# A change to a kernel

A Trainium2 kernel in raw Bass. Each change is traced through the code before it is run; then its result is given, and at the end why.

## The inputs

The reference program's inputs, by name, type and shape:

~~~text
x: float32 [4, 256, 128, 128]
L0_conv_conv1_w: float32 [256, 256]
L0_conv_bn1_s: float32 [256]
L0_conv_bn1_b: float32 [256]
L0_conv_q_w: float32 [32, 256]
L0_conv_q_b: float32 [32]
L0_conv_k_w: float32 [32, 256]
L0_conv_k_b: float32 [32]
L0_conv_v_w: float32 [256, 256]
L0_conv_v_b: float32 [256]
L0_conv_att_gamma: float32 []
L0_conv_bn2_s: float32 [256]
L0_conv_bn2_b: float32 [256]
L0_conv_conv2_w: float32 [256, 256]
L0_conv_bn3_s: float32 [256]
L0_conv_bn3_b: float32 [256]
~~~

## The kernel

This version passes the check below. Parts that the changes do not touch are left out, as marked.

~~~python
import concourse.bass as bass
from concourse import mybir
from contextlib import ExitStack
F32 = mybir.dt.float32
F32R = mybir.dt.float32r
F16 = mybir.dt.float16
ACT = mybir.ActivationFunctionType
ALU = mybir.AluOpType
AX = mybir.AxisListType
B, C, H, D = 4, 256, 128, 32
S = H // 2
N = S * S
P = 128
CH = C // P
IB = 512
NB = N // IB
IT = IB // P
JT = N // P
JC = N // IB
EU = IT * JC
BR = IB // S
UR = 8
DR = 8
PIECES = 4
VB = 2
VU = JT // VB
# ... lines 27 to 29 left out
DN, UP = 6, 5
FIRST_POOL = 2
def attention_block_kernel(nc, x, w1, s1, b1, wq, bq, wk, bk, wv, bv, gamma, s2, b2, w2, s3, b3,
                           ident_d, down_w, up_w, out):
    with ExitStack() as ctx:
# ... lines 35 to 38 left out
        def sem(name):
            return ctx.enter_context(nc.semaphore(name))
        xr = sb("xr", [P, NB, CH, BR, S])
# ... lines 42 to 52 left out
        win = sb("win", [P, 2, CH, BR + 2, S])
        xres = sb("xres", [P, 4, UR, H])
        xin = sb("xin", [P, 2, DR, H])
        rd = sb("rd", [P, UR // 2 + 1, S])
        rt = sb("rt", [P, UR // 2, 2, S])
        y2 = sb("y2", [P, UR, S])
        cd = sb("cd", [P, UR, S + 1])
        ct = sb("ct", [P, UR, S, 2])
# ... lines 61 to 68 left out
        uw = sb("uw", [P, S, 2])
# ... lines 70 to 87 left out
        par_ld, wts_ld = sem("par_ld"), sem("wts_ld")
        par_ok, wt_rdy, wt_ok, mem_ok, memv_ok = (sem(n) for n in ("par_ok", "wt_rdy", "wt_ok", "mem_ok", "memv_ok"))
        xin_ld = [sem(f"xin_ld{i}") for i in range(2)]
        xres_ld = [sem(f"xres_ld{i}") for i in range(4)]
        stored = [sem(f"stored{i}") for i in range(4)]
        down_p, down_v = sem("down_p"), sem("down_v")
        up_p, up_v = sem("up_p"), sem("up_v")
        up_added, up_relu = sem("up_added"), sem("up_relu")
        c1_rdy, c1_done = sem("c1_rdy"), sem("c1_done")
        qk_rdy, qk_hi, qk_done = sem("qk_rdy"), sem("qk_hi"), sem("qk_done")
        v_rdy, vh_rdy, v_done, vscale = sem("v_rdy"), sem("vh_rdy"), sem("v_done"), sem("vscale")
        amax_part, amax_rdy, bound_row, bound_one, bound_all = (
            sem(n) for n in ("amax_part", "amax_rdy", "bound_row", "bound_one", "bound_all"))
        qm_rdy, emx_rdy, emx_free, m_link, mt_rdy, m_rdy = (
            sem(n) for n in ("qm_rdy", "emx_rdy", "emx_free", "m_link", "mt_rdy", "m_rdy"))
        et_rdy, p_rdy, pl_rdy, pv_done = sem("et_rdy"), sem("p_rdy"), sem("pl_rdy"), sem("pv_done")
# ... lines 104 to 109 stand in the diff
            eng.wait_ge(s, value)
        def walk(eng, enter, block, leave, last_apart=False):
            def batch(b):
                enter(b)
                for n in range(3):
                    block(b, n, n)
                with eng.Fori(0, (NB - 4) // 2) as i:
                    block(b, i * 2 + 3, 3)
                    block(b, i * 2 + 4, 4)
                block(b, NB - 1, NB - 1)
                leave(b)
            batch(0)
            if last_apart:
                with eng.Fori(1, B - 1) as b:
                    batch(b)
                batch(B - 1)
            else:
                with eng.Fori(1, B) as b:
# ... lines 128 to 133 stand in the diff
                g = b * NB + n
                if isinstance(g, int) and g < back:
                    continue
# ... lines 137 to 147 stand in the diff
            return k % 2, (n * (2 * BR) + (k // 2) * UR)
        def dram_rows(t, b, half, row, rows):
            v = t[bass.ds(b, 1), half * P:(half + 1) * P, bass.ds(row, rows), :]
            return v.rearrange("o p r c -> (o p) r c")
        V_PIECES = PIECES - FIRST_POOL
        XRES_FIRST = NB * V_PIECES // 4
        POOL_FIRST = DN * NB * FIRST_POOL
        def down_count(b, d):
            return (b - 1) * (DN * NB * PIECES) + (POOL_FIRST + DN * d)
# ... lines 157 to 159 left out
        def _(sp):
# ... lines 161 to 164 left out
            for i, t in enumerate((bk, bk, bq, bq)):
                sp.dma_start(qkb[i * D:(i + 1) * D, :], t.unsqueeze(1)).then_inc(par_ld, 16)
# ... lines 167 to 169 left out
            sp.dma_start(uw[:], up_w.partition_broadcast(P)).then_inc(par_ld, 16)
# ... lines 171 to 188 left out
            def load_shortcut(j, u, b, n, k):
                half, row = piece_rows(n, k)
                s = xslot(j)
                uses = (u - s) // 4 if isinstance(u, int) else None
                at_least(sp, stored[s], (u - s) * 4 if uses is None else uses * 16)
                if isinstance(u, int) and u < 4:
                    sp.wait_ge(down_v, DN * NB * V_PIECES)
                sp.dma_start(xres[:, s], dram_rows(x, b, half, row, UR)).then_inc(xres_ld[s], 16)
            def enter(b):
                pass
            def blk(b, n, c):
                ups = {j: (u, ub, un, k) for j, u, ub, un, _, k in up_pieces(b, n, c)}
                for j in range(PIECES):
                    if not (isinstance(b, int) and b == B - 1):
                        i = n * PIECES + j
                        sp.wait_ge(down_p, down_count(b + 1, i - 1))
                        sp.dma_start(xin[:, j % 2], dram_rows(x, b + 1, j % 2, (n * 2 + j // 2) * DR, DR)).then_inc(
# ... lines 206 to 215 stand in the diff
        def down_piece(eng, ops, s, count, src, tmp, dst, first_small_row):
            pair = src.rearrange("p (r two) c -> p r two c", two=2)
            even, odd = pair[:, :, 0, :], pair[:, :, 1, :]
            rw = dw[:, bass.ds(first_small_row, DR // 2)].unsqueeze(2).broadcast_to([P, DR // 2, H])
            cw = dw[:, :].unsqueeze(1).broadcast_to([P, DR // 2, S])
            cols = even.rearrange("p r (c two) -> p r c two", two=2)
            ops.tensor_tensor(odd, odd, even, ALU.subtract).then_inc(s, 1)
            eng.wait_ge(s, count + 1)
            ops.tensor_tensor(odd, odd, rw, ALU.mult).then_inc(s, 1)
            eng.wait_ge(s, count + 2)
            ops.tensor_tensor(even, even, odd, ALU.add).then_inc(s, 1)
            eng.wait_ge(s, count + 3)
            ops.tensor_tensor(tmp, cols[:, :, :, 1], cols[:, :, :, 0], ALU.subtract).then_inc(s, 1)
            eng.wait_ge(s, count + 4)
# ... lines 230 to 235 stand in the diff
            ops.memset(ks[3 * D:P, :].bitcast(F32), 1.0).then_inc(mem_ok, 1)
            pool.wait_ge(mem_ok, 1)
            ops.memset(vh[:, :, C:C + 2], 1.0).then_inc(mem_ok, 1)
            pool.wait_ge(mem_ok, 2)
            ops.memset(ones[:], 1.0).then_inc(mem_ok, 1)
            pool.wait_ge(mem_ok, 3)
            ops.memset(cd[:], 0.0).then_inc(mem_ok, 1)
            pool.wait_ge(mem_ok, 4)
            pool.wait_ge(par_ld, 16 * N_PAR)
            for i in range(NB * FIRST_POOL):
                ck, j = divmod(i, FIRST_POOL)
                j += V_PIECES
                pool.wait_ge(xin_ld[i % 2], 16 * (i // 2 + 1))
# ... lines 249 to 289 stand in the diff
                        pool.wait_ge(xin_ld[j % 2], b * (16 * NB * PIECES // 2) + n * 32 + (16 * (fills + j // 2 + 1)))
                        small = (n * 2 + j // 2) * (DR // 2)
                        dst = xr[:, bass.ds(n, 1), j % 2, (j // 2) * (DR // 2):(j // 2 + 1) * (DR // 2), :]
                        down_piece(pool, ops, down_p, down_count(b + 1, i), xin[:, j % 2], dd[:],
                                   dst.rearrange("p o r c -> p (o r) c"), small)
# ... lines 295 to 304 stand in the diff
            def weights_of(s, t):
                act.wait_ge(et_rdy, s + 1)
                at_least(act, pv_done, s - 3)
                ops.activation(ph[:, t % 4, :], et[t % 2][:, :], ACT.Exp)
                at_least(act, pl_rdy, s - 1)
                ops.activation(pf[:, t % 2, :], et[t % 2][:, :], ACT.Exp).then_inc(p_rdy, 1)
            def relu_h(chunk, half):
                act.wait_ge(ot_done, chunk * 2 + (half + 1))
                ops.activation(hbuf[:, half, :], hbuf[:, half, :], ACT.Relu, bias=par[:, B2, half:half + 1],
                               scale=par[:, S2, half:half + 1]).then_inc(h_rdy, 1)
            def bn3(chunk, par_, half, first, last):
                act.wait_ge(cv_rdy, chunk * 2 + (half + 1))
                if half == 0:
                    at_least(act, up_p, (chunk - 1) * (UP * PIECES))
                    at_least(act, y_rdy, chunk * 2)
                new, old = win[:, par_, half], win[:, 1 - par_, half]
                cv = wrk[:, :].rearrange("p (r c) -> p r c", c=S)
                jobs = [(new[:, 0:1, :], cv[:, 0:1, :])] if first else [(old[:, BR + 1:BR + 2, :], cv[:, 0:1, :])]
                if last:
                    jobs.append((new[:, BR + 1:BR + 2, :], cv[:, BR - 1:BR, :]))
                if not first:
                    ops.copy(new[:, 0, :], old[:, BR, :])
# ... lines 327 to 338 stand in the diff
                u = 2 * ck + oh
                act.wait_ge(c1_rdy, b * (2 * NB) + (u + 1))
                ops.activation(a[:, oh, ck * IB:(ck + 1) * IB], acc[bank_of("conv1", u)][:, :], ACT.Relu,
                               bias=par[:, B1, oh:oh + 1], scale=par[:, S1, oh:oh + 1]).then_inc(c1_done, 1)
            def qk_high(b, ck):
                cs = slice(ck * IB, (ck + 1) * IB)
                act.wait_ge(qk_rdy, b * NB + (ck + 1))
                ps = acc[bank_of("qk", ck)]
# ... lines 347 to 350 left out
            def values_high(b, v):
# ... lines 352 to 354 left out
                ops.activation(vh[:, v * VB:(v + 1) * VB, 0:C], acc[bank_of("values", v)][:, :].rearrange("p (j c) -> p j c", c=C),
                               ACT.Copy, scale=vg[:, 2:3]).then_inc(vh_rdy, 1)
            def enter(b):
                at_least(act, ot_done, b * (2 * NB))
                for kind, i in A_SEQUENCE:
                    if kind == "conv1":
                        conv1_out(b, i // 2, i % 2)
                    elif kind == "qk":
# ... lines 363 to 367 left out
            def blk(b, n, c):
                g = held(act, b * NB + n)
                s0 = held(act, g * JT)
                ups = {j: (u, ub, un, k) for j, u, ub, un, _, k in up_pieces(b, n, c)}
                before = {}
# ... lines 373 to 392 stand in the diff
                            act.wait_ge(rl_rdy, g * IT + (it + 1))
                            ops.activation(osb[:, it, :], acc[it][:, 0:C], ACT.Copy, scale=rl[:, it:it + 1]).then_inc(acc_out, 1)
                    if t + AHEAD < JT or c < NB - 1:
                        weights_of(s0 + (t + AHEAD), (t + AHEAD) % JT)
            def leave(b):
# ... lines 398 to 413 stand in the diff
            ops.memset(qs[3 * D:P, :].bitcast(F32), 0.0).then_inc(memv_ok, 1)
            dve.wait_ge(par_ld, 16 * N_PAR)
            for i in (S1, S2, S3):
                ops.tensor_scalar(par[:, i, :], par[:, i, :], BN, None, ALU.mult)
            ops.tensor_scalar(par[:, BV, :], par[:, BV, :], gam[:, 0:1], None, ALU.mult).then_inc(par_ok, 1)
            dve.wait_ge(par_ok, 1)
            ops.tensor_tensor(par[:, BV, :], par[:, BV, :], par[:, S2, :], ALU.mult).then_inc(par_ok, 1)
            dve.wait_ge(par_ok, 2)
            ops.tensor_tensor(par[:, B2, :], par[:, B2, :], par[:, BV, :], ALU.add).then_inc(par_ok, 1)
            def transposed_weights():
                for i, dst in enumerate((w1t, wvt, w2t)):
# ... lines 425 to 427 left out
                for i in range(4):
                    last = ops.tensor_copy(wqk[:, :, i * D:(i + 1) * D],
                                           acc[3][:, 0:4 * D].rearrange("p (w h d) -> p w h d", w=2, h=CH)[:, i // 2])
                last.then_inc(wt_ok, 1)
                dve.wait_ge(wt_ok, 1)
                ops.scalar_tensor_tensor(wva[:], wvt[:], -1.0, wvt[:], ALU.mult, ALU.max).then_inc(wt_ok, 1)
# ... lines 434 to 443 left out
            def row_max(g, u, bank):
                dve.wait_ge(emx_rdy, g * EU + (u + 1))
                ops.reduce_max(mx[:, u % IT, u // IT:u // IT + 1], bank[:, :], AX.X).then_inc(emx_free, 1)
# ... lines 447 to 449 left out
            def shift(g):
# ... lines 451 to 453 left out
                ops.tensor_scalar(mn[:], m4[:], -1.0, LOG_P, ALU.mult, ALU.add).then_inc(m_link, 1)
# ... lines 455 to 457 left out
                ops.tensor_tensor(mhl[:, :, 1], mn[:], mhl[:, :, 0].bitcast(F32), ALU.subtract).then_inc(m_link, 1)
            def shift_rows(g, n):
                dve.wait_ge(mt_rdy, g + 1)
                ops.tensor_copy(qs[3 * D:3 * D + 2, bass.ds(n * IB, IB)], wrk[0:2, :]).then_inc(m_rdy, 1)
            def low_parts(s, t):
                dve.wait_ge(p_rdy, s + 1)
                at_least(dve, pv_done, s - 3)
                ops.tensor_tensor(pl[:, t % 4, :], pf[:, t % 2, :], ph[:, t % 4, :], ALU.subtract).then_inc(pl_rdy, 1)
            def copy_queries(n):
                ops.tensor_copy(qm[:, :], qs[0:3 * D, bass.ds(n * IB, IB)].bitcast(F32)).then_inc(qm_rdy, 1)
            def residual(chunk, n, half):
                dve.wait_ge(ot_rdy, chunk * 2 + (half + 1))
                at_least(dve, cv_rdy, chunk * 2)
# ... lines 471 to 486 stand in the diff
                dve.wait_ge(qk_hi, b * NB + (ck + 1))
                ps = acc[bank_of("qk", ck)]
                ops.tensor_copy(ks[2 * D:3 * D, cs], ks[0:D, cs].bitcast(F32))
                for t, r in ((ks, slice(D, 2 * D)), (qs, slice(2 * D, 3 * D))):
                    last = ops.scalar_tensor_tensor(t[r, cs], ps[r, :], qkb[r, :], t[r, cs].bitcast(F32), ALU.add, ALU.subtract)
                last.then_inc(qk_done, 1)
# ... lines 493 to 498 left out
            def values_low(b, v):
                dve.wait_ge(vh_rdy, b * VU + (v + 1))
                js = slice(v * VB, (v + 1) * VB)
                ops.scalar_tensor_tensor(vl[:, js, :], acc[bank_of("values", v)][:, :].rearrange("p (j c) -> p j c", c=C),
                                         vg[:, 2:3], vh[:, js, 0:C], ALU.mult, ALU.subtract).then_inc(v_done, 1)
            def enter(b):
                for kind, i in V_SEQUENCE:
                    if kind == "conv1":
                        if i % 2 == 0 and isinstance(b, int) and i // 2 + 2 < NB:
                            first_down(i // 2 + 2)
                    elif kind == "qk":
                        if i < NB - 1:
                            largest_a(b, i)
                        qk_low(b, i)
                    elif kind == "max":
                        row_max(b * NB, i, (emx, *et)[i % 3])
# ... lines 515 to 523 left out
                    elif kind == "scale":
# ... lines 525 to 528 left out
                        ops.tensor_scalar(vg[:, 3:4], vg[:, 0:1], gam[:, 0:1], 1.0 / V_TOP, ALU.mult, ALU.mult).then_inc(vscale, 1)
                        dve.wait_ge(vscale, b * 4 + 2)
                        ops.tensor_scalar(vg[:, 2:3], vg[:, 1:2], V_TOP, None, ALU.mult).then_inc(vscale, 1)
# ... lines 532 to 538 left out
            def row_sum(g, it):
                if it < IT - 1:
                    dve.wait_ge(acc_rdy, g * (IT - 1) + (it + 1))
                else:
                    dve.wait_ge(pv_done, g * JT + JT)
                ops.reciprocal(rl[:, it:it + 1], acc[it][:, C:C + 1]).then_inc(rl_rdy, 1)
            def blk(b, n, c):
                g = held(dve, b * NB + n)
                s0 = held(dve, g * JT)
                more = c < NB - 1
                ups = {j: u for j, u, _, _, _, _ in up_pieces(b, n, c)}
                if more:
                    copy_queries(n + 1)
                for t in range(JT):
# ... lines 553 to 556 left out
                    units = list(EMAX_AT[t]) if more else []
                    if units:
                        next_max(g + 1, units)
                    if t == JT - 1:
                        for it in range(IT):
                            row_sum(g, it)
                        dve.wait_ge(rl_rdy, g * IT + IT)
                        ops.tensor_scalar(osb[:, IT - 1, :], acc[IT - 1][:, 0:C], rl[:, IT - 1:IT], None,
                                          ALU.mult).then_inc(acc_out_v, 1)
                    if t + 2 < JT or more:
                        low_parts(s0 + (t + 2), (t + 2) % JT)
                    if units:
# ... lines 569 to 585 stand in the diff
            pe.wait_ge(wts_ld, 16 * 6)
            for i, nat in enumerate((osb[:, 0:2, :], osb[:, 2:4, :], hbuf[:, :, 0:C])):
                for h in range(CH):
                    for o in range(CH):
                        last = nc.tensor.transpose(acc[i][:, (h * CH + o) * P:(h * CH + o + 1) * P],
                                                   nat[:, o, h * P:(h + 1) * P], ident[:, :])
                last.then_inc(wt_rdy, 1)
            for i in range(2):
                for h in range(CH):
                    last = nc.tensor.transpose(acc[3][:, (i * CH + h) * D:(i * CH + h + 1) * D],
                                               hbuf[0:D, i, C + h * P:C + (h + 1) * P], ident[0:D, 0:D])
            last.then_inc(wt_rdy, 1)
# ... lines 598 to 600 left out
            def max_unit(g, u, bank, before):
                jc, it = divmod(u, IT)
# ... lines 603 to 607 left out
            def shift_transposes(g):
                pe.wait_ge(m_link, g * 4 + 4)
                for it in range(IT):
                    last = nc.tensor.transpose(wrk[0:2, it * P:(it + 1) * P], mhl[:, it, :].bitcast(F32), ident[:, :])
                last.then_inc(mt_rdy, 1)
# ... lines 613 to 616 left out
            def out_transposes(g, half):
                pe.wait_ge(acc_out, g * (IT - 1))
                pe.wait_ge(acc_out_v, g)
                if not half:
                    at_least(pe, y_rdy, g * 2 - 2)
                if half:
                    pe.wait_ge(ot_done, g * 2 - 1)
                for it in range(IT):
                    last = nc.tensor.transpose(wrk[:, it * P:(it + 1) * P], osb[:, it, half * P:(half + 1) * P], ident[:, :])
                last.then_inc(ot_rdy, 1)
            def conv2(chunk, half):
                pe.wait_ge(h_rdy, chunk * 2 + 2)
                if half:
                    pe.wait_ge(y_rdy, chunk * 2 + 1)
                for h in range(CH):
                    last = mm(wrk[:, :], w2t[:, h, half * P:(half + 1) * P], hbuf[:, h, :], start=h == 0, stop=h == CH - 1)
                last.then_inc(cv_rdy, 1)
            def conv1(b, ck, oh):
                if oh == 0:
                    if isinstance(b, int):
                        pe.wait_ge(down_v, DN * V_PIECES * (ck + 1))
                        pe.wait_ge(down_p, DN * FIRST_POOL * (ck + 1))
                    else:
                        pe.wait_ge(down_p, down_count(b, PIECES * (ck + 1)))
                for h in range(CH):
                    last = mm(acc[bank_of("conv1", 2 * ck + oh)][:, :], w1t[:, h, oh * P:(oh + 1) * P], xr[:, ck, h].rearrange("p r c -> p (r c)"),
                              start=h == 0, stop=h == CH - 1)
                last.then_inc(c1_rdy, 1)
            def qk(b, ck):
                pe.wait_ge(c1_done, b * (2 * NB) + (2 * ck + 2))
                for h in range(CH):
                    last = mm(acc[bank_of("qk", ck)][:, :], wqk[:, h, :], a[:, h, ck * IB:(ck + 1) * IB], start=h == 0,
                              stop=h == CH - 1)
                last.then_inc(qk_rdy, 1)
            def values(b, v):
                for jj in range(VB):
                    jt = v * VB + jj
                    for h in range(CH):
                        last = mm(acc[bank_of("values", v)][:, jj * C:(jj + 1) * C], a[:, h, jt * P:(jt + 1) * P], wvt[:, h, :],
                                  start=h == 0, stop=h == CH - 1)
                last.then_inc(v_rdy, 1)
            def bank_read(b, kind, i):
                p = RING.index((kind, i))
                if p < 4:
                    at_least(pe, acc_out, b * (NB * (IT - 1)))
                    at_least(pe, acc_out_v, b * NB)
                    return
                kind, i = RING[p - 4]
                done, per_batch = {"conv1": (c1_done, 2 * NB), "qk": (qk_done, NB), "values": (v_done, VU)}[kind]
                pe.wait_ge(done, b * per_batch + (i + 1))
            def enter(b):
                for kind, i in SEQUENCE:
                    if kind == "max":
                        if i % IT == 0:
                            pe.wait_ge(qk_done, b * NB + (i // IT + 1))
                        max_unit(b * NB, i, (emx, *et)[i % 3], i - 2)
                    elif kind == "bound_row":
                        pe.wait_ge(amax_rdy, b + 1)
                        at_least(pe, ot_done, b * (2 * NB))
                        for h in range(CH):
                            last = mm(wrk[0:1, 0:C], am1[:, h:h + 1], wva[:, h, :], start=h == 0, stop=h == CH - 1)
                        last.then_inc(bound_row, 1)
# ... lines 679 to 685 left out
                        if i == 0:
                            pe.wait_ge(m_rdy, b * NB + 1)
                        energies(b * (NB * JT) + i, i, 0)
                    elif kind in ("conv1", "qk", "values"):
                        bank_read(b, kind, i)
                        if kind == "conv1":
                            conv1(b, i // 2, i % 2)
                        elif kind == "qk":
                            qk(b, i)
                        else:
                            values(b, i)
            def blk(b, n, c):
# ... lines 698 to 703 stand in the diff
                    units = list(EMAX_AT[t]) if more else []
                    ahead = [u + AHEAD for u in steps if u + AHEAD < JT or more]
                    for it in range(IT):
                        if t == 0:
                            if c == 0:
                                pe.wait_ge(v_done, b * VU + (VU - IT + 1 + it))
                            elif it < IT - 1:
                                pe.wait_ge(acc_out, g * (IT - 1) + (it - 2))
                            else:
                                pe.wait_ge(acc_out_v, g)
                        pt = slice(it * P, (it + 1) * P)
                        for tt in steps:
                            mm(acc[it][:, 0:C + 1], ph[:, tt % 4, pt], vh[:, tt, 0:C + 1], start=tt == 0, stop=False)
                            mm(acc[it][:, 0:C], ph[:, tt % 4, pt], vl[:, tt, :], start=False, stop=False)
                            last = mm(acc[it][:, 0:C + 1], pl[:, tt % 4, pt], vh[:, tt, 0:C + 1], start=False, stop=tt == JT - 1)
                        if it == IT - 1:
                            last.then_inc(pv_done, len(steps))
                        elif t_end == JT - 1:
                            last.then_inc(acc_rdy, 1)
                        if ahead and (it == 2 or it == 0 and len(ahead) == 2):
# ... lines 724 to 726 left out
                            energies(s0 + e, e % JT, n + e // JT)
                        if units and it in ((1,) if len(EMAX_AT[t]) == 1 else (0, 3)):
                            u = units.pop(0)
                            if u == FIRST_IN_WRK:
                                at_least(pe, ot_done, g * 2)
                            if u == FIRST_AFTER_CONV2:
                                at_least(pe, y_rdy, g * 2)
# ... lines 734 to 743 stand in the diff
                for half in range(2):
                    out_transposes(b * NB + NB, half)
            def batch(b):
                enter(b)
                blk(b, 0, 0)
                with pe.Fori(1, NB - 1) as n:
                    blk(b, n, 1)
# ... lines 751 to 758 stand in the diff
PAR_OPS = 3
def _sequence(vector):
    seq = []
    for ck in range(NB):
        m = [("max", u) for u in range(IT * (ck - 2), IT * (ck - 1))] if ck >= 2 else []
        first, second, middle = [("conv1", 2 * ck)], [("conv1", 2 * ck + 1)], [("qk", ck - 1)] if ck else []
        seq += first + second + m[:3] + middle + m[3:] if vector else first + m[:2] + middle + m[2:3] + second + m[3:]
    m = [("max", u) for u in range(EU - 2 * IT, EU)]
# ... lines 767 to 773 stand in the diff
    for i in range(6, VU):
        seq.append(v[i])
        if i in beside:
            seq.append((beside[i], (i - 10) // 2))
    return seq
SEQUENCE, V_SEQUENCE = _sequence(False), _sequence(True)
A_SEQUENCE = [x for x in SEQUENCE if x != ("values", 0)]
A_SEQUENCE.insert(A_SEQUENCE.index(("qk", NB - 1)) + 1, ("values", 0))
RING = [x for x in SEQUENCE if x[0] in ("conv1", "qk", "values")]
assert [RING.index(("values", VU - IT + i)) % IT for i in range(IT)] == list(range(IT))
def bank_of(kind, i):
    return RING.index((kind, i)) % 4
AHEAD = 3
T_OT = (1, 5)
T_CV = (20, 22)
T_WRK = (8, T_CV[0])
EMAX_AT, MAX_BANK, MAX_BEFORE = [], [], []
_last = [None, None]
for _t in range(JT):
    _two = T_WRK[0] <= _t < T_WRK[1]
    _k = 0 if _t in (0, T_OT[0] + 1) else 2 if _t in (8, 10, 12, 14, 16, 18, 24, 25) else 1
    _k = min(_k, EU - len(MAX_BANK))
    EMAX_AT.append(range(len(MAX_BANK), len(MAX_BANK) + _k))
    for _i in range(_k):
        _b = 1 - MAX_BANK[-1] if _two or _i == 1 else 0
        MAX_BEFORE.append(0 if _last[_b] is None else _last[_b] + 1)
        _last[_b] = len(MAX_BANK)
        MAX_BANK.append(_b)
assert len(MAX_BANK) == EU
_wrk_units = [_u for _u in range(EU) if MAX_BANK[_u]]
FIRST_IN_WRK = _wrk_units[0]
LAST_BEFORE_CONV2 = max(_u for _u in _wrk_units if _u < EMAX_AT[T_CV[0]][0])
FIRST_AFTER_CONV2 = min(_u for _u in _wrk_units if _u > EMAX_AT[T_CV[1]][0])
# ... lines 807 to 813 stand in the diff
def kernel(**inputs):
    import numpy as np
    import concourse.bacc as bacc
    from concourse.bass_utils import run_bass_kernel_spmd
# ... lines 818 to 825 left out
    k = np.arange(S)
# ... lines 827 to 833 left out
~~~

## The check

Each version is built for the chip and then run in the instruction-level simulator with its race detector on. The run must end, and the outputs must be finite and agree with the reference within bounds. A version can fail by a data race, a semaphore race, a deadlock, NaN or inf, wrong values, a read of memory that it has not written, or a refusal by the build. The simulator fills memory that was never written with NaN and refuses most reads of bytes that still belong to an earlier tile. The race detector takes semaphore waits and drains, with what follows from them, as order. Queue order serves between TensorE's matmuls and transposes, except in the row-tile case below; on another engine it does not order a compute instruction's write after an earlier compute instruction's read, whatever the distance. It also counts as data races, when nothing orders them, two engines on one PSUM bank and 32-partition quadrant, reads included; two matmuls from different row tiles of one tiling mode into one bank and quadrant; and two Pool instructions in which different Q7 cores both read or both write the same 16 partitions, the cores being counted from each operand's start partition. A wait on an engine's compute instruction covers its earlier compute instructions. Most reads of SBUF or PSUM bytes last written under another tensor's name are refused, padding included.

## Change 1, to the kernel above

~~~diff
--- before.py
+++ after.py
@@ -104,6 +104,7 @@
         acc_rdy, rl_rdy, acc_out, acc_out_v = sem("acc_rdy"), sem("rl_rdy"), sem("acc_out"), sem("acc_out_v")
         ot_rdy, ot_done, h_rdy = sem("ot_rdy"), sem("ot_done"), sem("h_rdy")
         cv_rdy, y_rdy = sem("cv_rdy"), sem("y_rdy")
+        late_v = sem("late_v")
         def at_least(eng, s, value):
             if isinstance(value, int) and value <= 0:
                 return
@@ -128,6 +129,8 @@
                     batch(b)
         def held(eng, value):
             return value if isinstance(value, int) else eng.snap(value)
+        def is_last(b, c):
+            return isinstance(b, int) and b == B - 1 and c == NB - 1
         def up_pieces(b, n, c):
             for j in range(PIECES):
                 back = 3 if j < 3 else 2
@@ -137,11 +140,12 @@
                 wrap = c < back
                 yield (j, g * PIECES - 11 + j, b - 1 if wrap else b, n + NB - back if wrap else n - back,
                        (c - back) % 2, (1 + j) % PIECES)
-        LAST_PIECES = range(PIECES * (NB * B - 1) - 11 + PIECES, PIECES * NB * B)
-        def late_pieces():
-            for u in LAST_PIECES:
-                chunk = u // PIECES
-                yield (u + 3) % 4, u, B - 1, chunk - (B - 1) * NB, chunk % 2, u % PIECES
+            if is_last(b, c):
+                for j in range(PIECES, PIECES + MORE_LAST):
+                    yield j, (NB * B - 1) * PIECES - 11 + j, b, n - 2, (n - 2) % 2, (1 + j) % PIECES
+        def late_piece(u):
+            chunk = u // PIECES
+            return (u + 3) % 4, B - 1, chunk - (B - 1) * NB, chunk % 2, u % PIECES
         def xslot(j):
             return (j + 1) % 4
         def piece_rows(n, k):
@@ -206,10 +210,13 @@
                             xin_ld[j % 2], 16)
                     if j in ups:
                         load_shortcut(j, *ups[j])
+                for j in range(PIECES, len(ups)):
+                    load_shortcut(j, *ups[j])
             def leave(b):
                 pass
             walk(sp, enter, blk, leave, last_apart=True)
-            for j, u, ub, un, _, k in late_pieces():
+            for u in range(LATE, PIECES * NB * B):
+                j, ub, un, _, k = late_piece(u)
                 load_shortcut(j, u, ub, un, k)
             for s in range(4):
                 sp.wait_ge(stored[s], 16 * B * NB)
@@ -230,6 +237,30 @@
             ops.tensor_tensor(tmp, tmp, cw, ALU.mult).then_inc(s, 1)
             eng.wait_ge(s, count + 5)
             ops.tensor_tensor(dst, cols[:, :, :, 0], tmp, ALU.add).then_inc(s, 1)
+        def up_chain(eng, ops, s, base, n, par_, k, buffers, added):
+            rd_, rt_, y2_, cd_, ct_ = buffers
+            half, q = k % 2, k // 2
+            w = win[:, par_, half, q * (BR // 2):q * (BR // 2) + BR // 2 + 2, :]
+            R = UR // 2
+            ops.tensor_tensor(rd_, w[:, 1:R + 2, :], w[:, 0:R + 1, :], ALU.subtract).then_inc(s, 1)
+            eng.wait_ge(s, base + 1)
+            first = n * BR + q * R
+            for parity in range(2):
+                wt = uw[:, bass.ds(first, R), parity:parity + 1].broadcast_to([P, R, S])
+                last = ops.tensor_tensor(rt_[:, :, parity, :], rd_[:, parity:parity + R, :], wt, ALU.mult)
+            last.then_inc(s, 1)
+            eng.wait_ge(s, base + 2)
+            at_least(eng, up_v, added * 2)
+            mid = w[:, 1:R + 1, :].unsqueeze(2).broadcast_to([P, R, 2, S])
+            ops.tensor_tensor(y2_.rearrange("p (r two) c -> p r two c", two=2), mid, rt_, ALU.add).then_inc(s, 1)
+            eng.wait_ge(s, base + 3)
+            ops.tensor_tensor(cd_[:, :, 1:S], y2_[:, :, 1:S], y2_[:, :, 0:S - 1], ALU.subtract).then_inc(s, 1)
+            eng.wait_ge(s, base + 4)
+            at_least(eng, up_added, added * 2)
+            for parity in range(2):
+                wt = uw[:, :, parity].unsqueeze(1).broadcast_to([P, UR, S])
+                last = ops.tensor_tensor(ct_[:, :, :, parity], cd_[:, :, parity:parity + S], wt, ALU.mult)
+            last.then_inc(s, 1)
         @block.gpsimd
         def _(pool):
             ops = nc.gpsimd
@@ -249,41 +280,20 @@
                 small = (2 * ck + j // 2) * (DR // 2)
                 down_piece(pool, ops, down_p, DN * i, xin[:, i % 2], dd[:],
                            xr[:, ck, j % 2, (j // 2) * (DR // 2):(j // 2 + 1) * (DR // 2), :], small)
-            def up_piece(u, n, par_, k):
-                half, q = k % 2, k // 2
-                w = win[:, par_, half, q * (BR // 2):q * (BR // 2) + BR // 2 + 2, :]
-                R = UR // 2
-                base = u * UP
-                ops.tensor_tensor(rd[:], w[:, 1:R + 2, :], w[:, 0:R + 1, :], ALU.subtract).then_inc(up_p, 1)
-                pool.wait_ge(up_p, base + 1)
-                first = n * BR + q * R
-                for parity in range(2):
-                    wt = uw[:, bass.ds(first, R), parity:parity + 1].broadcast_to([P, R, S])
-                    last = ops.tensor_tensor(rt[:, :, parity, :], rd[:, parity:parity + R, :], wt, ALU.mult)
-                last.then_inc(up_p, 1)
-                pool.wait_ge(up_p, base + 2)
-                at_least(pool, up_v, u * 2)
-                mid = w[:, 1:R + 1, :].unsqueeze(2).broadcast_to([P, R, 2, S])
-                ops.tensor_tensor(y2[:].rearrange("p (r two) c -> p r two c", two=2), mid, rt[:], ALU.add).then_inc(up_p, 1)
-                pool.wait_ge(up_p, base + 3)
-                ops.tensor_tensor(cd[:, :, 1:S], y2[:, :, 1:S], y2[:, :, 0:S - 1], ALU.subtract).then_inc(up_p, 1)
-                pool.wait_ge(up_p, base + 4)
-                at_least(pool, up_added, u * 2)
-                for parity in range(2):
-                    wt = uw[:, :, parity].unsqueeze(1).broadcast_to([P, UR, S])
-                    last = ops.tensor_tensor(ct[:, :, :, parity], cd[:, :, parity:parity + S], wt, ALU.mult)
-                last.then_inc(up_p, 1)
+            def up_piece(u, n, par_, k, base, added):
+                up_chain(pool, ops, up_p, base, n, par_, k, (rd[:], rt[:], y2[:], cd[:], ct[:]), added)
             def enter(b):
                 if not (isinstance(b, int) and b == B - 1):
                     pool.wait_ge(c1_rdy, b * (2 * NB) + 2 * NB)
             def blk(b, n, c):
                 ups = {j: (u, un, pr, k) for j, u, _, un, pr, k in up_pieces(b, n, c)}
                 g = b * NB + n
-                for j in range(PIECES):
+                for j in range(max(PIECES, len(ups))):
                     if j in ups:
                         if j == 3:
                             pool.wait_ge(y_rdy, g * 2)
-                        up_piece(*ups[j])
+                        u = ups[j][0]
+                        up_piece(*ups[j], u * UP, u)
                     if not (isinstance(b, int) and b == B - 1):
                         i = n * PIECES + j
                         fills = NB * FIRST_POOL // 2
@@ -295,10 +305,13 @@
             def leave(b):
                 pass
             walk(pool, enter, blk, leave, last_apart=True)
-            for j, u, ub, un, pr, k in late_pieces():
-                if k == 0 and un == NB - 2:
+            before = LATE
+            for i, u in enumerate(LATE_POOL):
+                _, _, un, pr, k = late_piece(u)
+                if u == LATE_POOL_LAST_CHUNK:
                     pool.wait_ge(y_rdy, 2 * NB * B)
-                up_piece(u, un, pr, k)
+                up_piece(u, un, pr, k, (LATE + i) * UP, before)
+                before = LATE + LATE_ORDER.index(u) + 1
         @block.scalar
         def _(act):
             ops = nc.scalar
@@ -327,12 +340,12 @@
                 for dst, src in jobs + [(new[:, 1:BR + 1, :], cv)]:
                     done = ops.activation(dst, src, ACT.Identity, bias=par[:, B3, half:half + 1], scale=par[:, S3, half:half + 1])
                 done.then_inc(y_rdy, 1)
-            def final_relu(j, u):
-                act.wait_ge(up_added, u * 2 + 2)
+            def final_relu(j, i):
+                act.wait_ge(up_added, i * 2 + 2)
                 ops.activation(xres[:, xslot(j)], xres[:, xslot(j)], ACT.Relu).then_inc(up_relu, 1)
-            def store(j, u, b, n, k):
+            def store(j, i, b, n, k):
                 half, row = piece_rows(n, k)
-                act.wait_ge(up_relu, u + 1)
+                act.wait_ge(up_relu, i + 1)
                 act.dma_start(dram_rows(out, b, half, row, UR), xres[:, xslot(j)]).then_inc(stored[xslot(j)], 16)
             act.wait_ge(par_ok, PAR_OPS)
             def conv1_out(b, ck, oh):
@@ -373,20 +386,19 @@
                 if not (isinstance(g, int) and g < 3):
                     before = {j: (u, ub, un, k) for j, u, ub, un, _, k in
                               (up_pieces(b, n - 1, c - 1) if c else up_pieces(b - 1, NB - 1, NB - 1))}
+                t_cv, t_relu = (T_CV_LAST, T_RELU_LAST) if is_last(b, c) else (T_CV, T_RELU)
                 for t in range(JT):
                     if c > 0 and t in (T_OT[0] + 2, T_OT[1] + 2):
                         relu_h(g - 1, T_OT.index(t - 2))
-                    if t in (T_CV[0] + 1, T_CV[1] + 1) and not (isinstance(g, int) and g == 0):
-                        bn3(g - 1, (c - 1) % 2, T_CV.index(t - 1), c == 1, c == 0)
-                    if t in T_RELU[0:3] and T_RELU.index(t) in ups:
-                        j = T_RELU.index(t)
-                        final_relu(j, ups[j][0])
-                    if t - 1 in T_RELU[0:3] and T_RELU.index(t - 1) in ups:
-                        j = T_RELU.index(t - 1)
-                        store(j, *ups[j])
-                    if t == T_RELU[3] and 3 in before:
+                    if t in (t_cv[0] + 1, t_cv[1] + 1) and not (isinstance(g, int) and g == 0):
+                        bn3(g - 1, (c - 1) % 2, t_cv.index(t - 1), c == 1, c == 0)
+                    if t in t_relu and t_relu.index(t) in ups:
+                        final_relu(t_relu.index(t), ups[t_relu.index(t)][0])
+                    if t - 1 in t_relu and t_relu.index(t - 1) in ups:
+                        store(t_relu.index(t - 1), *ups[t_relu.index(t - 1)])
+                    if t == T_RELU_BEFORE and 3 in before:
                         final_relu(3, before[3][0])
-                    if t == T_RELU[3] + 1 and 3 in before:
+                    if t == T_RELU_BEFORE + 1 and 3 in before:
                         store(3, *before[3])
                     if t == JT - 1:
                         for it in range(IT - 1):
@@ -398,16 +410,17 @@
                 g1 = b * NB + NB
                 for half in range(2):
                     relu_h(g1 - 1, half)
-            walk(act, enter, blk, leave)
-            j, u, ub, un, _, k = list(up_pieces(B - 1, NB - 1, NB - 1))[3]
-            final_relu(j, u)
-            store(j, u, ub, un, k)
-            for j, u, ub, un, _, k in late_pieces():
-                if k == 0 and un == NB - 2:
-                    for half in range(2):
-                        bn3(NB * B - 1, (NB - 1) % 2, half, False, True)
+            walk(act, enter, blk, leave, last_apart=True)
+            ups = list(up_pieces(B - 1, NB - 1, NB - 1))
+            for j, u, ub, un, _, k in ups[len(T_RELU_LAST):]:
                 final_relu(j, u)
                 store(j, u, ub, un, k)
+            for half in range(2):
+                bn3(NB * B - 1, (NB - 1) % 2, half, False, True)
+            for i, u in enumerate(LATE_ORDER):
+                j, ub, un, _, k = late_piece(u)
+                final_relu(j, LATE + i)
+                store(j, LATE + i, ub, un, k)
         @block.vector
         def _(dve):
             ops = nc.vector
@@ -471,16 +484,19 @@
                 ops.scalar_tensor_tensor(hbuf[:, half, :], wrk[:, :], vg[:, 3:4], a[:, half, bass.ds(n * IB, IB)], ALU.mult,
                                          ALU.add).then_inc(ot_done, 1)
             def add_piece(j, u, part):
+                if part == 0:
+                    dve.wait_ge(up_p, u * UP + UP)
+                add_part(j, u, part, u, y2, ct)
+            def add_part(j, u, part, i, y2, ct):
                 rs = slice((part % 2) * (UR // 2), (part % 2 + 1) * (UR // 2))
                 xs = xres[:, xslot(j), rs, :]
                 if part == 0:
-                    dve.wait_ge(up_p, u * UP + UP)
                     dve.wait_ge(xres_ld[xslot(j)], (u - xslot(j)) * 4 + 16 * (XRES_FIRST + 1))
                 if part < 2:
                     xs4 = xs.rearrange("p r (c two) -> p r c two", two=2)
                     ops.tensor_tensor(xs4, xs4, y2[:, rs].unsqueeze(3).broadcast_to([P, UR // 2, S, 2]), ALU.add).then_inc(up_v, 1)
                 else:
-                    dve.wait_ge(up_v, u * 2 + (part - 1))
+                    dve.wait_ge(up_v, i * 2 + (part - 1))
                     ops.tensor_tensor(xs, xs, ct[:, rs].rearrange("p r c two -> p r (c two)"), ALU.add).then_inc(up_added, 1)
             def qk_low(b, ck):
                 cs = slice(ck * IB, (ck + 1) * IB)
@@ -569,17 +585,38 @@
                         next_max(g + 1, units)
                     if c > 0 and t in (T_OT[0] + 1, T_OT[1] + 1):
                         residual(g - 1, n - 1, T_OT.index(t - 1))
+                    t_add = T_ADD_LAST if is_last(b, c) else T_ADD
                     for j in ups:
                         for part in range(4):
-                            if t == T_ADD[j][part]:
+                            if t == t_add[j][part]:
                                 add_piece(j, ups[j], part)
             def leave(b):
                 for half in range(2):
                     residual(b * NB + (NB - 1), NB - 1, half)
-            walk(dve, enter, blk, leave)
-            for j, u, _, _, _, _ in late_pieces():
+            walk(dve, enter, blk, leave, last_apart=True)
+            free = xr[:].rearrange("p k h r c -> p (k h r c)")
+            sizes = [(UR // 2 + 1) * S, UR * S, UR * S, UR * (S + 1), 2 * UR * S]
+            at = [sum(sizes[:i]) for i in range(5)]
+            rd_, rt_, y2_, cd_, ct_ = (free[:, o:o + z] for o, z in zip(at, sizes))
+            cd_ = cd_.rearrange("p (r c) -> p r c", c=S + 1)
+            buffers = (rd_.rearrange("p (r c) -> p r c", c=S), rt_.rearrange("p (r two c) -> p r two c", two=2, c=S),
+                       y2_.rearrange("p (r c) -> p r c", c=S), cd_, ct_.rearrange("p (r c two) -> p r c two", two=2, c=S))
+            ops.memset(cd_, 0.0).then_inc(late_v, 1)
+            done = 1
+            for i, u in enumerate(LATE_ORDER):
+                j, _, un, pr, k = late_piece(u)
+                if u in LATE_POOL:
+                    dve.wait_ge(up_p, (LATE + LATE_POOL.index(u) + 1) * UP)
+                    y2_c, ct_c = y2, ct
+                else:
+                    dve.wait_ge(y_rdy, 2 * min(NB * B, u // PIECES + (2 if k > 1 else 1)))
+                    dve.wait_ge(late_v, done)
+                    up_chain(dve, ops, late_v, done, un, pr, k, buffers, LATE + i)
+                    done += UP
+                    dve.wait_ge(late_v, done)
+                    y2_c, ct_c = buffers[2], buffers[4]
                 for part in range(4):
-                    add_piece(j, u, part)
+                    add_part(j, u, part, LATE + i, y2_c, ct_c)
         @block.tensor
         def _(pe):
             mm = nc.tensor.matmul
@@ -698,6 +735,7 @@
                 g = held(pe, b * NB + n)
                 s0 = held(pe, g * JT)
                 more = c < NB - 1
+                t_cv = T_CV_LAST if is_last(b, c) else T_CV
                 for steps in [(t,) for t in range(JT - 2)] + [(JT - 2, JT - 1)]:
                     t, t_end = steps[0], steps[-1]
                     pe.wait_ge(pl_rdy, s0 + (t_end + 1))
@@ -734,10 +772,10 @@
                             max_unit(g + 1, u, (emx, wrk)[MAX_BANK[u]], MAX_BEFORE[u])
                     if c > 0 and t in T_OT:
                         out_transposes(g, T_OT.index(t))
-                    if t in T_CV and not (isinstance(g, int) and g == 0):
+                    if t in t_cv and not (isinstance(g, int) and g == 0):
                         if more and t == T_CV[0]:
                             pe.wait_ge(emx_free, (g + 1) * EU + LAST_BEFORE_CONV2 + 1)
-                        conv2(g - 1, T_CV.index(t))
+                        conv2(g - 1, t_cv.index(t))
                     if more and t == T_MT:
                         shift_transposes(g + 1)
             def leave(b):
@@ -751,8 +789,9 @@
                 blk(b, NB - 1, NB - 1)
                 leave(b)
             batch(0)
-            with pe.Fori(1, B) as b:
+            with pe.Fori(1, B - 1) as b:
                 batch(b)
+            batch(B - 1)
             for half in range(2):
                 conv2(NB * B - 1, half)
 N_PAR = 14
@@ -767,7 +806,7 @@
     v = [("values", i) for i in range(VU)]
     row, one, scale, qk = ("bound_row", 0), ("bound_all", 0), ("scale", 0), ("qk", NB - 1)
     if vector:
-        seq += [row, *m[0:3], one, m[3], qk, scale, m[4], m[5], v[0], m[6], v[1], m[7], *v[2:6]]
+        seq += [row, *m[0:3], one, m[3], scale, qk, v[0], m[4], m[5], v[1], m[6], v[2], m[7], *v[3:6]]
     else:
         seq += [v[0], m[0], m[1], qk, m[2], row, v[1], m[3], one, v[2], m[4], m[5], v[3], m[6], v[4], m[7], v[5]]
     beside = {6: "shift", 8: "shift_rows", 10: "energies", 12: "energies", 14: "energies"}
@@ -807,7 +846,17 @@
 T_SHIFT = 26
 T_MT = 27
 T_ADD = ((4, 5, 6, 8), (12, 13, 14, 16), (18, 20, 21, 22), (28, 29, 30, 30))
-T_RELU = (9, 17, 24, 1)
+T_RELU = (9, 17, 24)
+T_RELU_BEFORE = 1
+MORE_LAST = 2
+T_CV_LAST = (12, 14)
+T_ADD_LAST = ((1, 3, 4, 5), (7, 8, 9, 10), (11, 12, 13, 14), (20, 21, 22, 23), (25, 26, 27, 28), (30, 30, 31, 31))
+T_RELU_LAST = (6, 11, 16, 24, 29)
+LATE = PIECES * (NB * B - 1) - 11 + PIECES + MORE_LAST
+LATE_POOL = (119, 120, 122, 124, 126)
+LATE_ORDER = (119, 121, 120, 123, 122, 125, 124, 127, 126)
+LATE_POOL_LAST_CHUNK = 122
+assert LATE == 119 and sorted(LATE_ORDER) == list(range(LATE, PIECES * NB * B))
 _INS = ['x', 'L0_conv_conv1_w', 'L0_conv_bn1_s', 'L0_conv_bn1_b', 'L0_conv_q_w', 'L0_conv_q_b', 'L0_conv_k_w',
         'L0_conv_k_b', 'L0_conv_v_w', 'L0_conv_v_b', 'L0_conv_att_gamma', 'L0_conv_bn2_s', 'L0_conv_bn2_b',
         'L0_conv_conv2_w', 'L0_conv_bn3_s', 'L0_conv_bn3_b']
~~~

### Trace

1. Diff in order.
- New semaphore `late_v`; new helper `is_last(b, c)`.
- `up_pieces` yields two more pieces (j = 4, 5) in the last block; `late_piece(u)` replaces `late_pieces`.
- SP: loads the extra shortcut pieces into `xres` slots, then loops u from `LATE`.
- `up_chain` is factored out with explicit buffers; Pool's `up_piece` calls it; Pool's tail runs `LATE_POOL` only.
- ACT: `final_relu` and `store` take an order index; last-block times; `walk(act, ..., last_apart=True)`; new tail.
- DVE: `add_part`; `T_ADD_LAST`; `walk(dve, ..., last_apart=True)`; tail chains in memory carved from `xr`.
- PE: `t_cv`; batches become `batch(0)`, `Fori(1, B - 1)`, `batch(B - 1)`.
- `_sequence(True)`: "scale" before "qk", and v[0] to v[2] earlier. New constants.

2. Constants. S = 64, N = 4096, NB = 8, IT = 4, JT = 32, EU = 32, V_PIECES = 2. `LATE` = 4·31 − 11 + 4 + 2 = 119, which meets the assert. The last block (g = 31) yields u = 113..118. j = 4 is u = 117, chunk 29, k = (1+4)%4 = 1; j = 5 is u = 118, k = 2. `n - 2` = 5 is chunk 29 in batch 3. These are consistent.

3. Do Pool's counts line up? Before the tail Pool has done 119 pieces, up_p = 714. Tail bases are (119 + i)·6, continuous. DVE waits (119 + index + 1)·6 for a Pool piece, which is that piece's last increment (five increments in `up_chain`, against UP = 6?). Counting: subtract 1, mult pair 1, add 1, subtract 1, mult pair 1 gives five, and the constants line `DN, UP = 6, 5` says UP = 5 and DN = 6. Corrected: up_p = 595 before the tail, each piece 5. The formulae use UP throughout and hold.

4. May bn3 of chunk 31 overwrite the window of chunk 29 early? `at_least(act, up_p, (chunk - 1) * (UP * PIECES))` is 30·20 = 600, that is 120 Pool pieces, u = 0..119. Window 1 belonged to chunk 29, pieces 116..119, all on Pool and in order. Closed by that wait.

5. Can the new V_SEQUENCE deadlock? PE runs v0, m0, m1, qk7, m2, row, v1, m3, one, v2, m4, m5, v3, m6, v4, m7, v5. DVE runs row, m0..m2, one, m3, scale, qk7, v0, m4, m5, v1, m6, v2, m7, v3, v4, v5. DVE's scale needs PE's row and one, which precede m4. PE's m4 (unit 28) waits for `qk_done`, given by DVE's qk7, whose `qk_hi` needs only ACT's qk7. PE's v3 reuses v0's bank and needs v_done from DVE's v0; that needs ACT's v0, after the scale. v4 reuses qk7's bank, v5 reuses v1's. Every need points to an earlier entry. The bodies of row, one and scale are partly left out; the printed order gives no cycle.

6. Splitting off the last batch. The three engines ACT, DVE and PE formerly ran b = 1..3 with b a register. Now batch 3 is traced with `b = 3`, a Python int. Every `isinstance(b, int)` or `isinstance(g, int)` test must be checked again, since some use int as a synonym for "batch 0". `held` returns the int; `g < 3` and `g == 0` tests are false for g ≥ 24, so those are harmless. `at_least` with positive ints still waits.

7. PE, `conv1(b, ck, oh)`: with `if isinstance(b, int)` the waits are `down_v >= DN * V_PIECES * (ck + 1)` and `down_p >= DN * FIRST_POOL * (ck + 1)`. For b = 3, ck = 7 these are 96 and 96. The start left down_v = 6·16 = 96 and down_p = 96, so both are already met. The former branch waited `down_count(3, 32)` = 2·(6·8·4) + 96 + 6·32 = 672. That wait is gone in batch 3.

8. Does another wait order Pool's writes of `xr` before PE's reads in batch 3? Pool's block 23 (b = 2, n = 7) does, for each j, up piece u = 81 + j and then the down piece of chunk 7. DVE's block 23 adds u = 84 after `up_p >= 85 * 5`; a wait on an engine's compute instruction covers its earlier compute instructions, so pieces through j = 2 are covered, and so are chunks 0..6. The j = 3 down piece, written to `xr[:, 7, 1, 4:8]`, follows the last up piece of that block. The next up_p increment comes from batch 3's block 24, u = 85, for which Pool only waits `c1_rdy` where b is not the last (in `enter`, skipped for b = 3). DVE first needs it in `blk(3, 0, 0)`, after enter. So nothing printed orders that Pool write before the conv1(3, 7) matmuls reading `xr[:, 7]`. That is an unordered write and read.

9. DVE, `enter(b)`: `if i % 2 == 0 and isinstance(b, int) and i // 2 + 2 < NB: first_down(i // 2 + 2)`. With b = 3 this now fires for i = 0, 2, .., 10, giving first_down(2) .. first_down(7) a second time. The body of `first_down` is left out, but `conv1`'s `down_v` wait and SP's `if u < 4: sp.wait_ge(down_v, DN * NB * V_PIECES)` with `XRES_FIRST` show that DVE's first down pieces are staged in `xres` and counted on `down_v`. Repeated in batch 3, it would rework `xres` slots that by then carry shortcut rows loaded by SP and stored by ACT, and rewrite `xr` for chunks 2..7, already filled by Pool with batch 3.

10. Do `down_piece`'s own waits serve the second time? They are `eng.wait_ge(s, count + 1)` and so on. If the counts come from the chunk, as Pool's first pass does with `DN * i`, all lie at or below 96 and are met at once. Each DVE step then reads what the previous one wrote with no order; the Trainium skill says the Vector DRAIN does not make a same-engine read after write safe without a semaphore. PE's `conv1(3, 2, 0)` reading `xr[:, 2]` also races with the new DVE writes of first_down(2), since its 12·(ck+1) threshold on `down_v` passed in batch 0.

11. Does it hang instead? The added waits on loads and counters are for values long reached, so DVE goes on; extra `down_v` increments meet no exact wait. No stall appears on the printed lines.

12. Tail scratch, briefly. `free` in `xr` needs 320 + 512 + 512 + 520 + 1024 = 2888 elements of 8192. PE's last xr read precedes it through c1_rdy and the attention chain. `cd_` is zeroed under a `late_v` wait. The tail's `y2_`/`ct_` reuse waits on `late_v` and on `up_added` in order.

13. Weighing. The tail renumbering and V_SEQUENCE look sound. The certain fault is batch 3 being an int: PE drops its wait for Pool's down pieces, and DVE repeats the batch 0 down sampling over live `xres` and `xr`. Wrong values would follow too, but the race detector should meet unordered accesses to `xres` and `xr` first. The forecast is a data race.

Verdict before the run: it fails with a data race (chance of passing: 4 in 100).

### Result

The version failed with a data race.

~~~text
RaceCondition: Single-core race (core 0)
READ(xres) without proper synchronization with prior op WRITE(xres) which is DVE instruction #2462, but this READ is only synchronized with DVE instructions through #2460.
Prior Instruction I-36242 : DVE TensorTensor wait:S[xres_ld0]>=32 out=[dt.float32@xres_set+128:[[4096, 128], [256, 4], [1, 128]]] in=[dt.float32@xres_set+128:[[4096, 128], [256, 4], [1, 128]], dt.float32@xres_set:[[4096, 128], [256, 4], [1, 128]]] op=AluOpType.subtract  update:S[down_v]++1
Current Instruction I-36244 : DVE TensorTensor wait:S[down_v]>=25 out=[dt.float32@xres_set+128:[[4096, 128], [256, 4], [1, 128]]] in=[dt.float32@xres_set+128:[[4096, 128], [256, 4], [1, 128]], dt.float32@dw_set+16:[[64, 128], [1, 4], [0, 128]]] op=AluOpType.mult  update:S[down_v]++1
~~~

## Trying a fix

Steps 9 and 10 found it. Instruction I-36244 waits `down_v` >= 25, the first `down_v` wait of first_down(2) (24 + 1), long met, so it reads I-36242's `xres` unordered. Both `isinstance(b, int)` tests, DVE's and step 7's in `conv1`, must mean batch 0 only.

~~~diff
--- before.py
+++ after.py
@@ -521,5 +521,5 @@
                 for kind, i in V_SEQUENCE:
                     if kind == "conv1":
-                        if i % 2 == 0 and isinstance(b, int) and i // 2 + 2 < NB:
+                        if i % 2 == 0 and isinstance(b, int) and b == 0 and i // 2 + 2 < NB:
                             first_down(i // 2 + 2)
                     elif kind == "qk":
@@ -671,5 +671,5 @@
             def conv1(b, ck, oh):
                 if oh == 0:
-                    if isinstance(b, int):
+                    if isinstance(b, int) and b == 0:
                         pe.wait_ge(down_v, DN * V_PIECES * (ck + 1))
                         pe.wait_ge(down_p, DN * FIRST_POOL * (ck + 1))
~~~

Batch 3 no longer repeats `first_down`, and `conv1(3, 7)` again waits `down_p` >= 672, which Pool reaches in batch 2, so no wait is unreachable. The split batches, the longer last block and the tail stay. The remaining risks are a similar test on a left-out line and the tail in `xr`, which the first fault hid. The tail's slot and counter sums, recounted, agree: 600 for bn3 of chunk 31 is met by piece 119. Chance of passing: 82 in 100.

The patched version passed the check.

The pass confirms the patch as a whole: it cures the fault, because the repeated down sampling is no longer emitted in batch 3 and PE waits for Pool's pieces again. It adds no order beyond the first kernel's and gives up no part of the change. No run tested the `conv1` hunk alone. Naming `first_down(2)` rests on its left-out body, inferred from the count. The patched version was not run on a chip.

## Why change 1 failed

The rule that decides is the race detector's: a wait gives order only if its count cannot be met before the awaited instruction ends, and queue order on DVE does not stand in for it. Before the change, batches 1 to 3 ran with `b` a register, so neither test held there. The chip could compute wrong values too: the Trainium skill (VectorE page) says the DRAIN does not make a same-engine read-after-write safe without a semaphore.

The trace in hindsight. The forecast was right. Steps 6, 9 and 10 decided it: int used for batch 0, the repeated `first_down`, counts already met. Steps 9 and 10 rested on the left-out `first_down` body; the message bears out the staging in `xres` and a chunk-based count, but not the rewriting of `xr`.

Step 3 is false at "up_p = 714", "(119 + i)·6" and "(119 + index + 1)·6"; the values are 119·5 = 595, (119 + i)·5 and (119 + index + 1)·5, as UP = 5, which the step itself then finds, gives them. Step 12 names `up_added` for both `y2_` and `ct_`, but by `up_chain` that wait guards the reuse of `ct_`; the write of `y2_` waits for `up_v`.

The PE fault of steps 7 and 8 holds by the code (96 where 672 was awaited), but no run showed it alone. The patched version leaves the lines of steps 5 and 12 as the change made them, so its pass supports both: no deadlock from the new order and no race in the tail's scratch.

To carry over. When a loop's last iteration is peeled so that its index becomes a Python int, check every `isinstance(b, int)` test that had stood for the first iteration, and whether waits in re-emitted code name counts already reached.
